# A change to a kernel

A Trainium2 kernel in raw Bass. Each change is traced through the code before it is run; then its result is given, and at the end why.

## The inputs

From the reference program:

~~~python
kernel_name = 'mk_adaln_ffn_d2_seqx_r4_3d198b'
~~~

The reference program's inputs, by name, type and shape:

~~~text
x: float32 [32, 64, 1024]
cond_128: float32 [32, 128]
fside_S_0: float32 [64]
L0_cond_W0: float32 [128, 128]
L0_cond_b0: float32 [128]
L0_cond_W1: float32 [128, 128]
L0_cond_b1: float32 [128]
L0_cond_W2: float32 [128, 8]
L0_cond_b2: float32 [8]
L0_cond_weight: float32 [8, 64, 64, 1]
L0_cond_bias_k: float32 [8, 64]
L0_ffn_weight: float32 [1024, 1024]
L0_ffn_bias: float32 [1024]
L0_ffn_gate_w: float32 [8, 1024]
L0_ffn_in_channel_scale: float32 [8, 1024]
L0_ffn_out_channel_scale: float32 [8, 1024]
L1_cond_weight: float32 [64, 16, 9]
L1_cond_c_weight: float32 [64, 128]
L1_ffn_W: float32 [1024, 1024]
L1_ffn_b: float32 [1024]
L1_ffn_Wq: float32 [256, 1024]
L1_ffn_Wk: float32 [256, 1024]
L1_ffn_A: float32 [8, 16, 1024]
L1_ffn_Bm: float32 [8, 1024, 16]
~~~

## The kernel

This version passes the check below. Parts that the changes do not touch are left out, as marked.

~~~python
from contextlib import ExitStack
import concourse.bass as bass
from concourse import mybir
F32 = mybir.dt.float32
F32R = mybir.dt.float32r
ALU = mybir.AluOpType
ACT = mybir.ActivationFunctionType
AX = mybir.AxisListType
P = 128
B, S, H = 32, 64, 1024
TILES = B * S // P
PAIRS = TILES // 2
L8 = H // P
HALF = 512
E = 8
K8 = 8
R = 16
DK = 32
GROUPS, CG, TAPS = 4, 16, 9
NBG = 2 * GROUPS
NB = P + 1
# ... lines 22 to 25 left out
EP = 32
C_W0, C_CT, C_B0, C_B1 = 0, 128, 160, 161
C_W1, C_W2, C_CW = 162, 290, 298
C_GATE, C_ID, C_SEL = 362, 618, 746
# ... lines 30 to 35 left out
R_HALF, R_TILE, R_END = 136, 264, 392
def adaln_ffn_kernel(nc, x, consts, rows, mix, wsign, scales, bias0, toep, wearly, wlate, bm, bias1, out):
    x1_dram = nc.dram_tensor("x1_scratch", (TILES * P, H), F32, kind="Internal").ap()
    rows_dram = nc.dram_tensor("token_rows_scratch", (2, B, S), F32, kind="Internal").ap()
# ... lines 40 to 42 left out
    with ctx:
        def sb(name, shape, dt=F32):
            return ctx.enter_context(nc.sbuf_tensor(name, shape, dt))
        def sem(name):
            return ctx.enter_context(nc.semaphore(name))
        def sems(name):
            return [sem(f"{name}{p}") for p in range(2)]
        cst = sb("cst", [P, C_END])
        rws = sb("rws", [64, R_END])
# ... lines 52 to 58 stand in the diff
        parts = sb("parts", [P, 2, 2, L8, P], F32R)
        y_t = sb("y_t", [P, 2, L8, P])
# ... lines 61 to 68 stand in the diff
        row_bc = sb("row_bc", [P, 2, P])
        routing = sb("routing", [P, P])
        routing_hi = sb("routing_hi", [P, P], F32R)
        routing_t = sb("routing_t", [P, P], F32R)
        gate = sb("gate", [P, 64])
        logits_t = sb("logits_t", [P, P])
        qk = sb("qk", [P, 2, NQK // 2])
        wh = sb("wh", [P, NA])
        wh_t = sb("wh_t", [P, 2, P], F32R)
        hid = sb("hid", [P, 2, B])
        att = sb("att", [B, 64])
        att_t = sb("att_t", [K8, B])
# ... lines 81 to 91 stand in the diff
        ident = cst[:, C_ID:C_ID + P]
        bank = [ctx.enter_context(nc.psum_tensor(f"bank{k}", [P, HALF], F32)) for k in range(8)]
        consts_loaded = [sem(f"consts_loaded{k}") for k in range(3)]
        rows_loaded = sem("rows_loaded")
        mix_loaded = sem("mix_loaded")
        scales_loaded = sem("scales_loaded")
        bias0_loaded = sem("bias0_loaded")
        bias1_loaded = sem("bias1_loaded")
        x_loaded = sems("x_loaded")
        x_again_loaded = sems("x_again_loaded")
        aggb_loaded = sems("aggb_loaded")
        ctx_loaded = sems("ctx_loaded")
# ... lines 104 to 122 left out
        sign_loaded = [sem(f"sign_loaded{c}") for c in range(L8)]
# ... lines 124 to 128 left out
        y_done = sem("y_done")
# ... lines 130 to 142 left out
        u_ready = sem("u_ready")
        u_hi = sem("u_hi")
        u_lo = sem("u_lo")
        ffn0_done = sem("ffn0_done")
        out_scale_ready = sem("out_scale_ready")
        scaled = sem("scaled")
        xb_ready = sem("xb_ready")
        x1_ready = sem("x1_ready")
        x1_stored = sems("x1_stored")
# ... lines 152 to 158 stand in the diff
        qk_done = sem("qk_done")
        k_copied = sem("k_copied")
        qk_mult = sem("qk_mult")
        scores_ready = sem("scores_ready")
        score_max = sem("score_max")
        score_exp = sem("score_exp")
        score_rcp = sem("score_rcp")
        weights_ready = sem("weights_ready")
        wh_ready = sem("wh_ready")
# ... lines 168 to 171 left out
        band_loaded = sem("band_loaded")
# ... lines 173 to 183 left out
        def _(sp):
            def load_x(i, p):
                sp.dma_start(xs[:, p, :], tile_rows(x, 2 * i + p)).then_inc(x_loaded[p], 16)
            def load_row(row, i, p, loaded):
                src = row[0:1, bass.ds((2 * i + p) * P, P)]
                sp.dma_start(row_bc[:, p, :], src.broadcast_to([P, P])).then_inc(loaded[p], 16)
            def load_stage(p, src, n):
                sp.dma_start(stage[:, p, 0:n], src).then_inc(stage_loaded[p], 16)
            def load_consts(k, lo, hi):
                sp.dma_start(cst[:, lo:hi], consts[:, lo:hi]).then_inc(consts_loaded[k], 16)
# ... lines 194 to 205 left out
            for c in range(4, L8):
# ... lines 207 to 213 left out
            def load_again(i, p):
                sp.dma_start(resid[:, p, :], tile_rows(x, 2 * i + p)).then_inc(x_again_loaded[p], 16)
# ... lines 216 to 218 left out
            sp.dma_start(bias_bc[:, :], bias0.broadcast_to([P, H])).then_inc(bias0_loaded, 16)
            load_next(1, 1, 4)
            for p in range(2):
                sp.wait_ge(signs_ready, 7 + p)
                load_again(0, p)
            late_pairs = wlate.rearrange("q (k c) n -> k q (c n)", c=2)
            load_stage(1, bm, H)
            load_stage(0, wearly[:, 0, :], NW)
# ... lines 227 to 233 stand in the diff
            def replace_x1(i, p):
                store_x1(i, p)
                sp.wait_ge(x1_stored[p], 16 * (i + 1))
                load_again(i + 1, p)
            def next_chunk(i):
                sp.wait_ge(stage_hi[0], i + 1)
                sp.wait_ge(stage_lo[0], i + 1)
                load_stage(0, wearly[:, bass.ds(i + 1, 1), :].rearrange("p a n -> p (a n)"), NW)
            with sp.Fori(0, PAIRS - 3) as i:
                load_next(i + 2, 1, 4 * i + 8)
                replace_x1(i, 0)
                next_chunk(i)
# ... lines 246 to 278 stand in the diff
            store_x1(last, 0)
            store_x1(last, 1)
            def load_resid(i, p):
                sp.dma_start(resid[:, p, :], tile_rows(x1_dram, 2 * i + p)).then_inc(resid_loaded[p], 16)
            for p in range(2):
                sp.wait_ge(x1_stored[p], 16 * PAIRS)
                load_resid(0, p)
            def store_out(i, p, both):
                sp.wait_ge(out_ready, both)
                sp.dma_start(tile_rows(out, 2 * i + p), resid[:, p, :]).then_inc(out_stored[p], 16)
            with sp.Fori(0, PAIRS - 1) as i:
# ... lines 290 to 296 stand in the diff
                    load_resid(i + 1, p)
            store_out(last, 0, 4 * last + 2)
            for h in range(2):
                sp.wait_ge(out_ready, 4 * last + 3 + h)
                cols = slice(h * HALF, (h + 1) * HALF)
                sp.dma_start(tile_rows(out, TILES - 1)[:, cols], resid[:, 1, cols]).then_inc(out_stored[1], 16)
            for p in range(2):
                sp.wait_ge(out_stored[p], 16 * (PAIRS + p))
        @block.tensor
        def _(pe):
            mm = nc.tensor.matmul
            pe.wait_ge(consts_loaded[0], 16)
            mm(bank[0][:, 0:B], cst[:, C_W0:C_W0 + P], cst[:, C_CT:C_CT + B], start=True, stop=True).then_inc(mlp_done, 1)
            pe.wait_ge(consts_loaded[1], 16)
            pe.wait_ge(mlp_act, 1)
            mm(bank[0][:, B:2 * B], cst[:, C_W1:C_W1 + P], hid[:, 0, :], start=True, stop=True).then_inc(mlp_done, 1)
            pe.wait_ge(mlp_act, 2)
            mm(bank[2][0:B, 0:K8], hid[:, 1, :], cst[:, C_W2:C_W2 + K8], start=True, stop=True).then_inc(mlp_done, 1)
            mm(bank[7][0:B, 0:S], cst[:, C_CT:C_CT + B], cst[:, C_CW:C_CW + S], start=True, stop=True).then_inc(ctx_done, 1)
            pe.wait_ge(consts_loaded[2], 16)
            pe.wait_ge(att_tiled, 1)
            mm(bank[2][:, 0:P], rws[0:B, R_HALF:R_HALF + P], wh[0:B, :], start=True, stop=True).then_inc(att_spread, 1)
            pe.wait_ge(att_step, 4)
            nc.tensor.transpose(bank[3][0:K8, 0:B], att[:, 32:32 + K8], ident[0:B, 0:B]).then_inc(att_turned, 1)
            bias_k = rws[0:K8, R_BK:R_BK + S]
            def first_rows(p):
                pe.wait_ge(att_rep_ready, p + 1)
                for b in range(2 * p, 2 * p + 2):
                    last = mm(bank[4 + 2 * p][:, b * S:(b + 1) * S], att_rep[:, b, :], bias_k, start=True, stop=True)
# ... lines 326 to 328 left out
            mm(bank[5][0:B, 0:S], att_t[:, :], bias_k, start=True, stop=True).then_inc(aggb_done, 1)
# ... lines 330 to 332 left out
            def product_y(i, p):
                for c in range(L8):
                    for b in range(2):
                        for g in range(2):
                            at = c * P + g * S
                            rows = slice(b * S, (b + 1) * S)
                            made = mm(bank[b][g * S:(g + 1) * S, c * S:(c + 1) * S], xs[rows, p, at:at + S],
                                      agg[rows, p, :], start=True, stop=True)
                        if c == L8 - 1:
                            made.then_inc(y_done, 1)
            def product_logits(i, p, first_tile=False):
# ... lines 344 to 346 left out
                for c in range(L8):
                    at = slice(EP * (c % 4), EP * (c % 4) + EP)
                    made = mm(bank[2][at, 0:P], cst[:, C_GATE + c * EP:C_GATE + (c + 1) * EP], y_t[:, p, c, :],
                              start=(c < 4), stop=(c >= 4))
                made.then_inc(logits_made, 1)
            def sum_logits(i, p, first_tile=False):
# ... lines 353 to 355 left out
                mm(bank[2][:, 0:E], logits_t[:, :], cst[:, C_SEL:C_SEL + E], start=True, stop=True).then_inc(logits_done, 1)
# ... lines 357 to 361 left out
            def product_scales(i, p, first_tile=False, copied=1):
# ... lines 363 to 366 left out
                for c in range(4):
                    for h in range(2):
                        rows = slice(32 * h, 32 * h + 32)
                        made = mm(bank[2 + h][:, c * P:(c + 1) * P], scale_w[rows, c * P:(c + 1) * P],
                                  routing_t[rows, :], start=True, stop=True)
                        if c == 3:
                            made.then_inc(in_scale_done, 1)
                    if c < 2:
                        rows = slice(64 + 32 * c, 96 + 32 * c)
                        mm(bank[6 + c][:, :], routing_t[rows, :], scale_w[rows, :], start=True,
                           stop=True).then_inc(out_scale_done, 1)
            def ffn0_step(i, p, k, first_tile=False):
# ... lines 379 to 387 left out
                last = mm(bank[4 + h][:, :], parts[:, p, a, c, :], signs[:, c, h * HALF:(h + 1) * HALF],
# ... lines 389 to 401 left out
            def period0(i, p, one, two=None, three=None):
                for k in range(32):
                    if k == TURN_AT:
                        turn_routing(*one)
                    if k == BLOCK_AT:
                        if three:
                            inputs_of_y(*three)
                        if two:
                            product_logits(*two)
                        if three:
                            product_y(*three)
                        product_scales(*one, copied=2 if two else 1)
                    if k == SUM_AT and two:
                        sum_logits(*two)
                    ffn0_step(i, p, k)
# ... lines 417 to 432 left out
                    sum_logits(1, 0)
                ffn0_step(0, 0, k, True)
            period0(0, 1, (1, 0), (1, 1), (2, 0))
            with pe.Fori(1, PAIRS - 2) as i:
                period0(i, 0, (i, 1), (i + 1, 0), (i + 1, 1))
                period0(i, 1, (i + 1, 0), (i + 1, 1), (i + 2, 0))
            last_i = PAIRS - 1
            period0(last_i - 1, 0, (last_i - 1, 1), (last_i, 0), (last_i, 1))
# ... lines 441 to 468 stand in the diff
                return mm(dst, parts[:, p, a, c, :], w(b, c), start=(k == 0), stop=(close and k == 23))
            def period1(i, p, ni, q, late_ready=None):
                pe.wait_ge(z_hi, 4 * i + 2 * p + 2)
                pe.wait_ge(z_lo, 4 * i + 2 * p + 2)
                for h in range(2):
                    for k in range(24):
                        if late_ready and h == 0 and k == 21:
                            pe.wait_ge(stage_hi[0], 8)
                            pe.wait_ge(stage_lo[0], 8)
                        if h == 1 and k == 12 and ni is not None:
                            inputs_of_conv(ni, q)
                            if late_ready:
                                pe.wait_ge(out_scale_ready, 2 * TILES)
                            else:
                                pe.wait_ge(out_ready, 4 * i + 2 * p)
# ... lines 484 to 490 stand in the diff
                for k in range(24):
                    z_step(o[0][:, :], lambda b, c: early[:, b, c, 2 * NH:NW], p, k, False)
                pe.wait_ge(wh_ready, 2 * i + p + 1)
                nc.tensor.transpose(bank[3][:, NH:NH + P], wh[:, :], ident).then_inc(wh_turned, 1)
                if late_ready:
                    pe.wait_ge(late_hi, 4)
                    pe.wait_ge(late_lo, 4)
                def add_lora(h):
                    for k, (a, b) in enumerate(PRODUCTS):
                        last = mm(o[h][:, :], wh_t[:, a, :], lora[:, b, h * HALF:(h + 1) * HALF],
# ... lines 501 to 513 left out
            pe.wait_ge(z_biased, 2)
            pe.wait_ge(u_ready, 2 * TILES)
            period1(0, 0, 0, 1, True)
            def gates(i, p):
                pe.wait_ge(qk_mult, 2 * i + p)
                pe.wait_ge(z_biased, 4 * i + 2 * p + 2)
# ... lines 520 to 533 left out
        def _(act):
            do = nc.scalar.activation
            act.dma_start(rws[:, :], rows).then_inc(rows_loaded, 16)
            act.dma_start(mix_w[:, :, :], mix).then_inc(mix_loaded, 16)
# ... lines 538 to 542 left out
            do(att[:, 16:16 + K8], att[:, 0:K8], ACT.Exp, bias=att[:, 8:9], accum_out=att[:, 9:10]).then_inc(att_exp, 1)
            act.wait_ge(att_turned, 1)
            def repeat_first(p):
                pair = bank[3][0:K8, 2 * p:2 * p + 2].rearrange("k (b a) -> k b a", a=1)
                do(att_rep[:, 2 * p:2 * p + 2, :], pair.broadcast_to([K8, 2, P]), ACT.Copy).then_inc(att_rep_ready, 1)
            def copy_first(p):
                act.wait_ge(first_rows_done, p + 1)
                do(row_bc[:, p, :], bank[4 + 2 * p][:, p * P:(p + 1) * P], ACT.Copy).then_inc(first_rows_ready, 1)
            repeat_first(0)
            do(att_t[:, :], bank[3][0:K8, 0:B], ACT.Copy).then_inc(att_t_ready, 1)
# ... lines 553 to 569 left out
            def spread_routing(i, p):
                act.wait_ge(gate_rcp, 2 * i + p + 1)
                do(routing[:, :].rearrange("p (a e) -> p a e", e=E),
                   gate[:, 8:16].rearrange("p (a e) -> p a e", a=1).broadcast_to([P, P // E, E]), ACT.Copy,
# ... lines 574 to 577 left out
            def round_parts(i, p, src, ready, done, cols, halves=(0, 1)):
                for h in halves:
                    act.wait_ge(ready, 4 * i + 2 * p + h + 1)
                    do(cols(parts[:, p, 0], h), cols(src, h), ACT.Copy).then_inc(done, 1)
            by_block = lambda a, h: a[:, 4 * h:4 * h + 4, :]
            by_token = lambda a, h: a[:, :, 64 * h:64 * h + 64]
# ... lines 584 to 588 left out
            def round_stage(p, n, loaded, dst):
                act.wait_ge(stage_loaded[p], loaded)
                do(dst, stage[:, p, 0:n], ACT.Copy).then_inc(stage_hi[p], 1)
            def round_u(i, p, fresh=False):
                if not fresh:
                    act.wait_ge(ffn0_done, 4 * i + 2 * p - 2)
                round_parts(i, p, y_t[:, p], u_ready, u_hi, by_block)
# ... lines 596 to 603 left out
            for c in range(5, L8):
# ... lines 605 to 610 left out
            act.wait_ge(signs_ready, L8)
# ... lines 612 to 618 left out
            def period0(i, p, one, two=None, chunk=None):
                if one:
                    round_routing(*one)
                copy_out_scale(i, p, 1)
                if chunk is not None:
                    round_stage(0, NW, (chunk + 1) * 16, early[:, 0, bass.ds(chunk, 1), :].rearrange("p a n -> p (a n)"))
                if two:
                    copy_logits(*two)
                if one:
                    round_u(*one)
                if two:
                    gate_exps(*two)
                    spread_routing(*two)
                if one:
                    copy_out_scale(*one, 0)
            period0(0, 1, (1, 0), (1, 1), 0)
            with act.Fori(1, PAIRS - 1) as i:
                period0(i, 0, (i, 1), (i + 1, 0))
                period0(i, 1, (i + 1, 0), (i + 1, 1), i)
# ... lines 638 to 644 stand in the diff
                act.wait_ge(late_loaded[k], 16)
                do(wlate_s[:, 0, 2 * k:2 * k + 2, :].rearrange("p c n -> p (c n)"), late_src[k],
                   ACT.Copy).then_inc(late_hi, 1)
            def period1(i, p, ni, q):
                nq, n0 = NQK // 2, NH - NQK // 2
                act.wait_ge(qk_done, 4 * i + 2 * p + 1)
                do(qk[:, 0, 0:n0], bank[2][:, nq:NH], ACT.Copy).then_inc(k_copied, 1)
                act.wait_ge(qk_done, 4 * i + 2 * p + 2)
                do(qk[:, 0, n0:nq], bank[3][:, 0:nq - n0], ACT.Copy).then_inc(k_copied, 1)
                act.wait_ge(score_max, 4 * i + 2 * p + 2)
# ... lines 655 to 665 stand in the diff
            last = PAIRS - 1
            period1(last, 0, last, 1)
            period1(last, 1, None, None)
        @block.vector
        def _(dve):
            v = nc.vector
            v.memset(raw[0:64, :, :, 0:1], 0.0).then_inc(pads_zeroed, 1)
            v.memset(raw[64:128, :, :, P:NB], 0.0).then_inc(pads_zeroed, 1)
            dve.wait_ge(rows_loaded, 16)
            dve.wait_ge(mlp_done, 3)
            v.tensor_tensor(att[:, 0:K8], bank[2][0:B, 0:K8], rws[0:B, R_B2:R_B2 + K8], ALU.add).then_inc(att_step, 1)
            dve.wait_ge(att_step, 1)
            v.tensor_reduce(att[:, 8:9], att[:, 0:K8], AX.X, ALU.max, negate=True).then_inc(att_step, 1)
# ... lines 679 to 681 left out
            v.scalar_tensor_tensor(att_tiles, att[:, 16:16 + K8].rearrange("b (t k) -> b t k", t=1).broadcast_to([B, TILES, K8]),
                                   att[:, 10:11], rws[0:B, R_TILE:R_TILE + P].rearrange("b (t k) -> b t k", t=TILES),
                                   ALU.mult, ALU.mult).then_inc(att_tiled, 1)
            v.tensor_scalar(att[:, 32:32 + K8], att[:, 16:16 + K8], att[:, 10:11], None, ALU.mult).then_inc(att_step, 1)
            dve.wait_ge(att_spread, 1)
            v.tensor_copy(att_bc[:, :, :].rearrange("p t k -> p (t k)"), bank[2][:, 0:P]).then_inc(att_bc_ready, 1)
            def mix_kernels(i, p, first_tile=False):
# ... lines 689 to 691 left out
                v.tensor_tensor(weighted[:, :, :], mix_w[:, :, :], att_bc[:, bass.ds(t, 1), :].broadcast_to([P, S, K8]),
                                ALU.mult).then_inc(agg_weighted, 1)
                dve.wait_ge(agg_weighted, t + 1)
                v.tensor_reduce(agg[:, p, :], weighted[:, :, :], AX.X, ALU.add).then_inc(agg_ready, 1)
# ... lines 696 to 699 left out
            v.tensor_tensor(tok_rows[:, 1, :], bank[7][0:B, 0:S], rws[0:B, R_FS:R_FS + S], ALU.add).then_inc(tok_rows_ready, 1)
            mix_kernels(0, 1)
            dve.wait_ge(aggb_done, 1)
            v.tensor_copy(tok_rows[:, 0, :], bank[5][0:B, 0:S]).then_inc(tok_rows_ready, 1)
            def add_mix_bias(i, p, first_tiles=False):
# ... lines 705 to 709 left out
                for b in range(2):
                    dve.wait_ge(y_done, 4 * i + 2 * p + b + 1)
                    tokens = slice(b * S, (b + 1) * S)
                    v.tensor_tensor(y_t[:, p, :, tokens], bank[b][:, :].rearrange("p (c t) -> p c t", c=L8),
                                    row_bc[:, p:p + 1, tokens].broadcast_to([P, L8, S]), ALU.add).then_inc(y_biased, 1)
# ... lines 715 to 720 left out
            def split_routing(i, p):
                dve.wait_ge(routing_rounded, 2 * i + p + 1)
                v.scalar_tensor_tensor(routing_t[:, :], routing_hi[:, :].bitcast(F32), cst[:, C_RLO:C_RLO + 1],
                                       bank[3][:, 0:P], ALU.mult, ALU.add).then_inc(routing_split, 1)
            def scale_in(i, p):
                for h in range(2):
                    dve.wait_ge(in_scale_done, 4 * i + 2 * p + h + 1)
                    y_h = y_t[:, p, 4 * h:4 * h + 4, :]
                    v.tensor_tensor(y_h, bank[2 + h][:, :].rearrange("p (c t) -> p c t", c=4), y_h,
                                    ALU.mult).then_inc(u_ready, 1)
            def take_rest(i, p, src, rounded, done, cols, halves=(0, 1)):
                for h in halves:
                    dve.wait_ge(rounded, 4 * i + 2 * p + h + 1)
                    v.tensor_tensor(cols(parts[:, p, 1], h), cols(src, h), cols(parts[:, p, 0], h).bitcast(F32),
                                    ALU.subtract).then_inc(done, 1)
            def scale_out(i, p, h):
# ... lines 737 to 739 left out
                v.tensor_tensor(o, bank[4 + h][:, :], o, ALU.mult).then_inc(scaled, 1)
            by_block = lambda a, h: a[:, 4 * h:4 * h + 4, :]
            by_token = lambda a, h: a[:, :, 64 * h:64 * h + 64]
            def rest_of_u(i, p, h):
                take_rest(i, p, y_t[:, p], u_hi, u_lo, by_block, (h,))
            add_mix_bias(0, 0, True)
            dve.wait_ge(scale_hi, 1)
            v.scalar_tensor_tensor(scale_w[:, :], bias_bc[:, 0:HALF], cst[:, C_SLO:C_SLO + 1], scale_w[:, :].bitcast(F32),
                                   ALU.mult, ALU.add).then_inc(scale_ready, 1)
# ... lines 749 to 758 left out
            mix_kernels(1, 1)
            add_mix_bias(1, 0)
            split_routing(0, 1)
            scale_out(0, 0, 0)
            scale_in(0, 1)
            rest_of_u(0, 1, 0)
            route_max(1, 0)
            rest_of_u(0, 1, 1)
# ... lines 767 to 777 stand in the diff
                if two:
                    route_max(*two)
                rest_of_u(*one, 1)
                if two:
                    route_sum(*two)
# ... lines 783 to 813 stand in the diff
                cols = slice(2 * k, 2 * k + 2)
                hi, lo = (wlate_s[:, a, cols, :].rearrange("p c n -> p (c n)") for a in range(2))
                v.tensor_tensor(lo, late_src[k], hi.bitcast(F32), ALU.subtract).then_inc(late_lo, 1)
            rest_of_late(1)
            rest_of_late(3)
            def period1(i, p, ni, q):
                t1 = 2 * i + p + 1
                dve.wait_ge(k_copied, 2 * t1)
                v.tensor_tensor(qk[:, 1, :], bank[2][:, 0:NQK // 2], qk[:, 0, :], ALU.mult).then_inc(qk_mult, 1)
                dve.wait_ge(qk_mult, t1)
                v.tensor_reduce(gate[:, 24:32], qk[:, 1, :].rearrange("p (e d) -> p e d", e=E), AX.X,
                                ALU.add).then_inc(scores_ready, 1)
                dve.wait_ge(scores_ready, t1)
                v.tensor_reduce(gate[:, 5:6], gate[:, 24:32], AX.X, ALU.max, negate=True).then_inc(score_max, 1)
                dve.wait_ge(score_max, 2 * t1 - 1)
                v.tensor_scalar(gate[:, 2:3], gate[:, 5:6], float(DK) ** -0.5, None, ALU.mult).then_inc(score_max, 1)
                dve.wait_ge(score_exp, t1)
                v.reciprocal(gate[:, 6:7], gate[:, 3:4]).then_inc(score_rcp, 1)
                dve.wait_ge(score_rcp, t1)
                w = gate[:, 16:24].rearrange("p (e a) -> p e a", a=1).broadcast_to([P, E, R])
                v.scalar_tensor_tensor(wh[:, :].rearrange("p (e r) -> p e r", e=E), w, gate[:, 6:7],
# ... lines 835 to 848 stand in the diff
                    o = resid[:, p, h * HALF:(h + 1) * HALF]
                    v.tensor_tensor(o, bank[4 + 2 * p + h][:, :], o, ALU.add).then_inc(out_ready, 1)
            with dve.Fori(0, PAIRS - 1) as i:
                period1(i, 0, i, 1)
                period1(i, 1, i + 1, 0)
            period1(last, 0, last, 1)
            period1(last, 1, None, None)
        @block.gpsimd
        def _(pool):
            g = nc.gpsimd
            def add_bias0(i, p):
                pool.wait_ge(x_again_loaded[p], 16 * (i + 1))
                g.tensor_tensor(resid[:, p, :], resid[:, p, :], bias_bc[:, :], ALU.add).then_inc(xb_ready, 2)
            def make_x1(i, p, h):
                pool.wait_ge(xb_ready, 4 * i + 2 * p + 2)
                pool.wait_ge(scaled, 4 * i + 2 * p + h + 1)
                cols = slice(h * HALF, (h + 1) * HALF)
                g.tensor_tensor(resid[:, p, cols], os_sb[:, cols], resid[:, p, cols], ALU.add).then_inc(x1_ready, 1)
            def rest_of_stage(p, n, rounded, dst, hi):
                pool.wait_ge(stage_hi[p], rounded)
                g.tensor_tensor(dst, stage[:, p, 0:n], hi.bitcast(F32), ALU.subtract).then_inc(stage_lo[p], 1)
            def split_chunk(chunk):
                hi, lo = (early[:, a, bass.ds(chunk, 1), :].rearrange("p a n -> p (a n)") for a in range(2))
                rest_of_stage(0, NW, chunk + 1, lo, hi)
            def period0(before, now, chunk=None):
                make_x1(*before, 1)
                add_bias0(*now)
                if chunk is not None:
                    split_chunk(chunk)
                make_x1(*now, 0)
# ... lines 879 to 882 left out
            period0((0, 0), (0, 1), 0)
            rest_of_stage(1, H, 1, lora[:, 1, :], lora[:, 0, :])
            with pool.Fori(1, PAIRS - 1) as i:
                period0((i - 1, 1), (i, 0))
                period0((i, 0), (i, 1), i)
            last = PAIRS - 1
            period0((last - 1, 1), (last, 0))
            make_x1(last, 0, 1)
            pool.wait_ge(z_lo, 2)
            split_chunk(last)
            add_bias0(last, 1)
            make_x1(last, 1, 0)
            make_x1(last, 1, 1)
            for k in (0, 2):
                pool.wait_ge(late_hi, k + 1)
                hi, lo = (wlate_s[:, a, 2 * k:2 * k + 2, :].rearrange("p c n -> p (c n)") for a in range(2))
                g.tensor_tensor(lo, late_src[k], hi.bitcast(F32), ALU.subtract).then_inc(late_lo, 1)
            pool.wait_ge(bias1_loaded, 16)
# ... lines 901 to 909 stand in the diff
def lay_out(a):
    import numpy as np
    f = {k: np.asarray(v) for k, v in a.items()}
    z = lambda *s: np.zeros(s, np.float32)
    perm = lambda w, axis: np.moveaxis(np.moveaxis(w, axis, -1).reshape(*np.moveaxis(w, axis, -1).shape[:-1], P, L8)
                                       .swapaxes(-1, -2).reshape(np.moveaxis(w, axis, -1).shape), -1, axis)
    turned = lambda w: w.reshape(w.shape[0], P, L8).transpose(1, 2, 0)
    consts = z(P, C_END)
    consts[:, C_W0:C_W0 + P] = f["L0_cond_W0"]
    consts[:, C_W1:C_W1 + P] = f["L0_cond_W1"]
    consts[:, C_W2:C_W2 + K8] = f["L0_cond_W2"]
    consts[:, C_CW:C_CW + S] = f["L1_cond_c_weight"].T
# ... lines 922 to 924 left out
    consts[:, C_GATE:C_ID].reshape(P, L8, EP)[:, :, 0:E] = turned(f["L0_ffn_gate_w"])
    consts[:, C_SEL:C_SEL + E] = np.arange(P)[:, None] % EP == np.arange(E)[None]
    consts[:, C_ID:C_ID + P] = np.eye(P, dtype=np.float32)
    rows = z(64, R_END)
    rows[0:B, R_B2:R_B2 + K8] = f["L0_cond_b2"]
    rows[0:B, R_FS:R_FS + S] = f["fside_S_0"]
    rows[0:K8, R_BK:R_BK + S] = f["L0_cond_bias_k"]
    consts[:, C_RLO] = -((np.arange(P) // (2 * E)) % 2)
    consts[:, C_SLO] = (np.arange(P) // E) % 2
    consts[:, C_SSG] = 1 - 2 * consts[:, C_SLO]
    batch = np.arange(B)[:, None]
    rows[0:B, R_HALF:R_HALF + P] = batch % 2 == np.arange(P)[None] // S
    rows[0:B, R_TILE:R_TILE + P] = batch // 2 == np.arange(P)[None] // K8
    mix = np.tile(f["L0_cond_weight"].reshape(K8, S, S).transpose(2, 1, 0), (2, 1, 1))
    scales = np.concatenate([np.tile(perm(f[name], 1)[:, h * HALF:(h + 1) * HALF], (4, 1))
                             for name in ("L0_ffn_in_channel_scale", "L0_ffn_out_channel_scale") for h in range(2)])
    wsign = turned(perm(f["L0_ffn_weight"], 0))
    cw = f["L1_cond_weight"].reshape(GROUPS, CG, CG, TAPS)
    toep = z(2, L8, CG, GROUPS, L8, CG)
    for l in range(L8):
# ... lines 945 to 951 stand in the diff
    bm = perm(f["L1_ffn_Bm"], 1).transpose(0, 2, 1).reshape(NA, H)
    return dict(x=perm(f["x"], 2).reshape(TILES * P, H), consts=consts, rows=rows, mix=mix, wsign=wsign,
                scales=scales, bias0=perm(f["L0_ffn_bias"], 0)[None], toep=toep, wearly=wearly,
                wlate=w1[:, :, HALF:], bm=bm, bias1=perm(f["L1_ffn_b"], 0)[None])
def kernel(**inputs):
    import numpy as np
    import concourse.bacc as bacc
    from concourse.bass_utils import run_bass_kernel_spmd
# ... lines 960 to 962 left out
    for name in _INS:
        a = np.ascontiguousarray(given[name])
        arrays[f"in_{name}"] = a
        args.append(nc.dram_tensor(f"in_{name}", a.shape, mybir.dt.from_np(a.dtype), kind="ExternalInput").ap())
    out = nc.dram_tensor("out_tokens", (TILES * P, H), F32, kind="ExternalOutput").ap()
# ... lines 968 to 970 left out
    return got.reshape(B, S, L8, P).swapaxes(2, 3).reshape(B, S, H)
~~~

## The check

Each version is built for the chip and then run in the instruction-level simulator with its race detector on. The run must end, and the outputs must be finite and agree with the reference within bounds. A version can fail by a data race, a semaphore race, a deadlock, NaN or inf, wrong values, a read of memory that it has not written, or a refusal by the build. The simulator fills memory that was never written with NaN and refuses most reads of bytes that still belong to an earlier tile.

## Change 1, to the kernel above

~~~diff
--- before.py
+++ after.py
@@ -52,7 +52,7 @@
         late = sb("late", [P, 2 * L8 * HALF], F32R)
         early = sb("early", [P, 2, L8, NW], F32R)
         lora = sb("lora", [P, 2, H], F32R)
-        band = sb("band", [P, 2 * GROUPS, P])
+        band = sb("band", [P, 4, GROUPS, S])
         late_raw = sb("late_raw", [P, 2, H])
         stage = sb("stage", [P, 2, NW])
         scale_w = sb("scale_w", [P, HALF], F32R)
@@ -61,8 +61,8 @@
         work = sb("work", [P, 3, H])
         xs = sb("xs", [P, 2, H])
         raw = sb("raw", [P, 2, NBG, NB])
-        mix_w = sb("mix_w", [P, S, K8])
-        weighted = sb("weighted", [P, S, K8])
+        raw_turned = sb("raw_turned", [P, 2, NBG, P])
+        mixes = sb("mixes", [P, 2, S, K8])
         agg = sb("agg", [P, 2, S])
         att_bc = sb("att_bc", [P, TILES, K8])
         bias_bc = sb("bias_bc", [P, H])
@@ -81,11 +81,14 @@
         tok_rows = sb("tok_rows", [B, 2, S])
         signs = late[:, :].rearrange("p (c n) -> p c n", c=L8)
         wlate_s = late[:, :].rearrange("p (a c n) -> p a c n", a=2, c=L8)
+        mix_w, weighted = mixes[:, 0, :, :], mixes[:, 1, :, :]
         z_t = y_t[:, 0, :, :]
+        steps_in = xs[:, 1, :].rearrange("p (n q) -> p n q", n=NBG)
+        pairs_in = mixes[:, :, :, :].rearrange("p a s k -> p (a s k)").rearrange("p (n q) -> p n q", n=NBG)
         os_sb = work[:, 0, :]
         resid = work[:, 1:3, :]
         sign_src = [stage[:, 0, 0:H], stage[:, 1, 0:H], late_raw[:, 0, :], late_raw[:, 1, :], os_sb,
-                    band[:, :, :].rearrange("p a n -> p (a n)"), resid[:, 0, :], resid[:, 1, :]]
+                    band[:, :, :, :].rearrange("p a g n -> p (a g n)"), resid[:, 0, :], resid[:, 1, :]]
         att_tiles = wh[0:B, :].rearrange("b (t k) -> b t k", t=TILES)
         att_rep = qk[0:K8, :, :].rearrange("k a n -> k (a n)").rearrange("k (b r) -> k b r", b=4)
         late_src = [late_raw[:, 0, :], late_raw[:, 1, :], stage[:, 1, 0:H], xs[:, 0, :]]
@@ -152,7 +155,9 @@
         pads_zeroed = sem("pads_zeroed")
         raw_loaded = sems("raw_loaded")
         conv_done = sem("conv_done")
-        conv_halved = sem("conv_halved")
+        conv_partial = sem("conv_partial")
+        conv_in_ready = sem("conv_in_ready")
+        band_made = sem("band_made")
         z_biased = sem("z_biased")
         z_hi = sem("z_hi")
         z_lo = sem("z_lo")
@@ -227,7 +232,7 @@
             load_next(2, 0, 6)
             for k in range(2):
                 sp.dma_start(late_raw[:, k, :], late_pairs[k]).then_inc(late_loaded[k], 16)
-            sp.dma_start(band[:, :, :].rearrange("p a n -> p (a n)"), toep).then_inc(band_loaded, 16)
+            sp.dma_start(band[:, :, :, :].rearrange("p a g n -> p (a g n)"), toep).then_inc(band_loaded, 16)
             def store_x1(i, p):
                 sp.wait_ge(x1_ready, 4 * i + 2 * p + 2)
                 sp.dma_start(tile_rows(x1_dram, 2 * i + p), resid[:, p, :]).then_inc(x1_stored[p], 16)
@@ -246,33 +251,38 @@
                 load_next(i + 3, 0, 4 * i + 10)
                 replace_x1(i, 1)
             late_i, last = PAIRS - 3, PAIRS - 1
-            def load_raw(i, p):
+            def load_raw(i, p, turned):
                 sp.wait_ge(x1_stored[p], 16 * (i + 1))
                 src = tile_rows(x1_dram, 2 * i + p).rearrange("(n c) (l q) -> l c n q", c=CG, l=L8)
                 half = L8 // 2
                 for lo in range(2):
                     for l in range(half):
-                        part = (lo * half + l) * CG
+                        part = slice((lo * half + l) * CG, (lo * half + l + 1) * CG)
                         at = 1 - lo
-                        sp.dma_start(raw[part:part + CG, p, :, at:at + P],
-                                     src[(1 - lo) * half + l]).then_inc(raw_loaded[p], 16)
+                        if turned:
+                            dst, l_in = raw_turned[part, p, :, :], lo * half + l
+                        else:
+                            dst, l_in = raw[part, p, :, at:at + P], (1 - lo) * half + l
+                        sp.dma_start(dst, src[l_in]).then_inc(raw_loaded[p], 16)
             load_next(last, 1, 4 * late_i + 8)
             sp.wait_ge(pads_zeroed, 2)
-            load_raw(0, 0)
+            load_raw(0, 0, False)
             replace_x1(late_i, 0)
             next_chunk(late_i)
+            load_raw(0, 0, True)
             replace_x1(late_i, 1)
             sp.wait_ge(stage_hi[1], 1)
             sp.wait_ge(stage_lo[1], 1)
             sp.dma_start(stage[:, 1, 0:H], late_pairs[2]).then_inc(late_loaded[2], 16)
             sp.wait_ge(y_done, 2 * TILES - 2)
             sp.dma_start(xs[:, 0, :], late_pairs[3]).then_inc(late_loaded[3], 16)
+            load_raw(0, 1, False)
             for p in range(2):
                 sp.wait_ge(y_biased, 4 * last + 2 * p + 2)
                 load_row(ctx_row, 0, p, ctx_loaded)
             replace_x1(last - 1, 0)
             next_chunk(last - 1)
-            load_raw(0, 1)
+            load_raw(0, 1, True)
             replace_x1(last - 1, 1)
             sp.wait_ge(xb_ready, 2 * TILES)
             sp.dma_start(bias_bc[:, :], bias1.broadcast_to([P, H])).then_inc(bias1_loaded, 16)
@@ -290,7 +300,8 @@
                 for p in range(2):
                     both = 4 * i + 2 * p + 2
                     sp.wait_ge(z_biased, both)
-                    load_raw(i + 1, p)
+                    load_raw(i + 1, p, False)
+                    load_raw(i + 1, p, True)
                     load_row(ctx_row, i + 1, p, ctx_loaded)
                     store_out(i, p, both)
                     sp.wait_ge(out_stored[p], 16 * (i + 1))
@@ -441,28 +452,25 @@
             period0(last_i - 1, 1, (last_i, 0), (last_i, 1))
             period0(last_i, 0, (last_i, 1))
             def inputs_of_conv(i, p):
-                pe.wait_ge(raw_loaded[p], (i + 1) * (16 * L8))
-            def product_conv(p, other):
-                low, high = slice(0, S), slice(S, P)
-                steps = ((low, 1, slice(0, P)), (high, 0, slice(0, P)), (low, 0, low), (high, 1, high))
+                pe.wait_ge(conv_in_ready, 6 * i + 3 * p + 3)
+            def product_conv(other):
+                into = ((bank[0], bank[1]), (bank[other], bank[other + 1]))
                 for n in range(NBG):
-                    for k, (rows, s, cols) in enumerate(steps):
-                        into = (bank[n // 4], bank[other + n // 4])[k % 2]
-                        at = (n % 4) * P
-                        for g in range(2):
-                            last = mm(into[g * S:(g + 1) * S, at + cols.start:at + cols.stop],
-                                      raw[rows, p, n, s + g * S:s + (g + 1) * S],
-                                      band[rows, s * GROUPS + n % 4, cols], start=(k < 2), stop=(k >= 2))
-                        if n % 4 == 3 and k >= 2:
-                            last.then_inc(conv_done, 1)
+                    for a, src in enumerate((steps_in, pairs_in)):
+                        for r in range(2):
+                            rows = slice(r * S, (r + 1) * S)
+                            for g in range(2):
+                                last = mm(into[a][r][g * S:(g + 1) * S, n * S:(n + 1) * S],
+                                          src[rows, n, g * S:(g + 1) * S], band[rows, a, n % 4, :], start=True, stop=True)
+                            if n == NBG - 1 and a == 1:
+                                last.then_inc(conv_done, 1)
             for k in range(32):
                 if k == CONV0_AT:
                     pe.wait_ge(y_biased, 2 * TILES)
-                    pe.wait_ge(band_loaded, 16)
-                    pe.wait_ge(pads_zeroed, 2)
+                    pe.wait_ge(band_made, 5)
                     pe.wait_ge(u_ready, 2 * TILES)
                     inputs_of_conv(0, 0)
-                    product_conv(0, 2)
+                    product_conv(2)
                 ffn0_step(last_i, 1, k)
             def z_step(dst, w, p, k, close=True):
                 c, (a, b) = k // 3, PRODUCTS[k % 3]
@@ -484,7 +492,7 @@
                         last = z_step(bank[2 + h][:, 0:NH], lambda b, c: early[:, b, c, h * NH:(h + 1) * NH], p, k)
                     last.then_inc(qk_done, 1)
                 if ni is not None:
-                    product_conv(q, 4 + 2 * q)
+                    product_conv(4 + 2 * q)
                 if late_ready:
                     pe.wait_ge(scaled, 2 * TILES)
                 o = [bank[4 + 2 * p], bank[5 + 2 * p]]
@@ -638,7 +646,7 @@
             last = PAIRS - 1
             period0(last, 0, (last, 1))
             act.wait_ge(ffn0_done, 2 * TILES - 2)
-            round_parts(0, 0, z_t, z_biased, z_hi, by_token)
+            round_parts(0, 0, z_t, z_biased, z_hi, by_block)
             period0(last, 1, None, None, last)
             act.wait_ge(ffn0_done, 2 * TILES)
             for k in range(4):
@@ -655,11 +663,11 @@
                 do(gate[:, 16:24], gate[:, 24:32], ACT.Exp, bias=gate[:, 2:3], scale=float(DK) ** -0.5,
                    accum_out=gate[:, 3:4]).then_inc(score_exp, 1)
                 if ni is not None:
-                    round_parts(ni, q, z_t, z_biased, z_hi, by_token, (0,))
+                    round_parts(ni, q, z_t, z_biased, z_hi, by_block, (0,))
                 act.wait_ge(wh_turned, 2 * i + p + 1)
                 do(wh_t[:, 0, :], bank[3][:, NH:NH + P], ACT.Copy).then_inc(wh_hi, 1)
                 if ni is not None:
-                    round_parts(ni, q, z_t, z_biased, z_hi, by_token, (1,))
+                    round_parts(ni, q, z_t, z_biased, z_hi, by_block, (1,))
             with act.Fori(0, PAIRS - 1) as i:
                 period1(i, 0, i, 1)
                 period1(i, 1, i + 1, 0)
@@ -767,11 +775,36 @@
             route_sum(1, 0)
             add_mix_bias(1, 1)
             mix_kernels(2, 0)
-            def period0(i, p, before, one, two=None, three=None, four=None):
+            def add_context(i, p, other):
+                dve.wait_ge(ctx_loaded[p], 16 * (i + 1))
+                dve.wait_ge(z_lo, 4 * i + 2 * p)
+                dve.wait_ge(conv_done, 4 * i + 2 * p + 2)
+                by_group = lambda made: made[:, :].rearrange("p (n l c) -> p n l c", n=NBG, l=4)
+                first, second = (z_t[:, 4 * h:4 * h + 4, :].rearrange("p l (n c) -> p n l c", c=CG) for h in range(2))
+                add = row_bc[:, p:p + 1, :].rearrange("p l (n c) -> p n l c", c=CG).broadcast_to([P, NBG, 4, CG])
+                steps = 6 * i + 3 * p
+                v.tensor_tensor(first, by_group(bank[other]), add, ALU.add).then_inc(conv_partial, 1)
+                dve.wait_ge(conv_partial, steps + 1)
+                v.tensor_tensor(second, first, by_group(bank[1]), ALU.subtract).then_inc(conv_partial, 1)
+                v.tensor_tensor(first, by_group(bank[0]), first, ALU.add).then_inc(conv_partial, 1)
+                dve.wait_ge(conv_partial, steps + 3)
+                v.tensor_tensor(first, by_group(bank[other + 1]), first, ALU.add).then_inc(z_biased, 1)
+                v.tensor_tensor(second, second, by_group(bank[other + 1]), ALU.subtract).then_inc(z_biased, 1)
+            def conv_inputs(p):
+                low, high = slice(0, S), slice(S, P)
+                v.tensor_tensor(steps_in, raw[:, p, :, 0:P], raw[:, p, :, 1:NB], ALU.subtract).then_inc(conv_in_ready, 1)
+                v.tensor_tensor(pairs_in[low], raw[low, p, :, 1:NB], raw_turned[low, p], ALU.add).then_inc(conv_in_ready, 1)
+                v.tensor_tensor(pairs_in[high], raw_turned[high, p], raw[high, p, :, 0:P], ALU.subtract).then_inc(conv_in_ready, 1)
+            def period0(i, p, before, one, two=None, three=None, four=None, conv=False):
                 scale_out(*before, 1)
                 split_routing(*one)
                 if four:
                     mix_kernels(*four)
+                if conv:
+                    dve.wait_ge(raw_loaded[0], 32 * L8)
+                    dve.wait_ge(pads_zeroed, 2)
+                    dve.wait_ge(y_done, 2 * TILES)
+                    conv_inputs(0)
                 scale_out(i, p, 0)
                 scale_in(*one)
                 rest_of_u(*one, 0)
@@ -783,31 +816,29 @@
                 if three:
                     add_mix_bias(*three)
             period0(0, 1, (0, 0), (1, 0), (1, 1), (2, 0), (2, 1))
+            dve.wait_ge(band_loaded, 16)
+            low, high = slice(0, S), slice(S, P)
+            v.tensor_tensor(band[:, 1], band[:, 1], band[:, 3], ALU.add).then_inc(band_made, 1)
+            v.tensor_scalar(band[:, 2], band[:, 2], 0.5, None, ALU.mult).then_inc(band_made, 1)
+            dve.wait_ge(band_made, 2)
+            v.tensor_scalar(band[:, 1], band[:, 1], 0.5, None, ALU.mult).then_inc(band_made, 1)
+            dve.wait_ge(band_made, 3)
+            v.tensor_tensor(band[low, 1], band[low, 1], band[low, 2], ALU.add).then_inc(band_made, 1)
+            v.tensor_tensor(band[high, 1], band[high, 1], band[high, 2], ALU.subtract).then_inc(band_made, 1)
             with dve.Fori(1, PAIRS - 2) as i:
                 period0(i, 0, (i - 1, 1), (i, 1), (i + 1, 0), (i + 1, 1), (i + 2, 0))
                 period0(i, 1, (i, 0), (i + 1, 0), (i + 1, 1), (i + 2, 0), (i + 2, 1))
             last = PAIRS - 1
             period0(last - 1, 0, (last - 2, 1), (last - 1, 1), (last, 0), (last, 1))
             period0(last - 1, 1, (last - 1, 0), (last, 0), (last, 1))
-            period0(last, 0, (last - 1, 1), (last, 1))
+            period0(last, 0, (last - 1, 1), (last, 1), conv=True)
             scale_out(last, 0, 1)
-            def add_context(i, p, other, halves=(0, 1)):
-                dve.wait_ge(ctx_loaded[p], 16 * (i + 1))
-                dve.wait_ge(z_lo, 4 * i + 2 * p)
-                by_group = lambda made: made[:, :].rearrange("p (n l c) -> p n l c", n=4, l=L8)
-                for h in halves:
-                    zt = z_t[:, :, 64 * h:64 * h + 64].rearrange("p l (n c) -> p n l c", c=CG)
-                    add = row_bc[:, p:p + 1, 64 * h:64 * h + 64].rearrange("p l (n c) -> p n l c", c=CG)
-                    dve.wait_ge(conv_done, 8 * i + 4 * p + 2 * h + 1)
-                    v.tensor_tensor(zt, by_group(bank[h]), add.broadcast_to([P, 4, L8, CG]),
-                                    ALU.add).then_inc(conv_halved, 1)
-                    dve.wait_ge(conv_done, 8 * i + 4 * p + 2 * h + 2)
-                    dve.wait_ge(conv_halved, 4 * i + 2 * p + h + 1)
-                    v.tensor_tensor(zt, by_group(bank[other + h]), zt, ALU.add).then_inc(z_biased, 1)
             dve.wait_ge(u_lo, 2 * TILES)
             add_context(0, 0, 2)
-            take_rest(0, 0, z_t, z_hi, z_lo, by_token)
+            take_rest(0, 0, z_t, z_hi, z_lo, by_block)
             scale_out(last, 1, 0)
+            dve.wait_ge(raw_loaded[1], 32 * L8)
+            conv_inputs(1)
             scale_out(last, 1, 1)
             def rest_of_late(k):
                 dve.wait_ge(late_hi, k + 1)
@@ -835,14 +866,13 @@
                                        bank[3][:, NH - NA:NH].rearrange("p (e r) -> p e r", e=E),
                                        ALU.mult, ALU.mult).then_inc(wh_ready, 1)
                 if ni is not None:
-                    add_context(ni, q, 4 + 2 * q, (0,))
+                    add_context(ni, q, 4 + 2 * q)
                 dve.wait_ge(wh_hi, t1)
                 v.tensor_tensor(wh_t[:, 1, :], bank[3][:, NH:NH + P], wh_t[:, 0, :].bitcast(F32),
                                 ALU.subtract).then_inc(wh_lo, 1)
                 if ni is not None:
-                    take_rest(ni, q, z_t, z_hi, z_lo, by_token, (0,))
-                    add_context(ni, q, 4 + 2 * q, (1,))
-                    take_rest(ni, q, z_t, z_hi, z_lo, by_token, (1,))
+                    take_rest(ni, q, z_t, z_hi, z_lo, by_block, (0,))
+                    take_rest(ni, q, z_t, z_hi, z_lo, by_block, (1,))
                 dve.wait_ge(resid_ready, t1)
                 for h in range(2):
                     dve.wait_ge(ffn1_done, 4 * i + 2 * p + h + 1)
@@ -901,9 +931,21 @@
             def add_bias1(i, p):
                 pool.wait_ge(resid_loaded[p], 16 * (i + 1))
                 g.tensor_tensor(resid[:, p, :], resid[:, p, :], bias_bc[:, :], ALU.add).then_inc(resid_ready, 1)
+            def conv_inputs(i, p):
+                pool.wait_ge(conv_done, 4 * i + 2 * p)
+                pool.wait_ge(raw_loaded[p], (i + 1) * (32 * L8))
+                low, high = slice(0, S), slice(S, P)
+                done = 6 * i + 3 * p
+                g.tensor_tensor(steps_in, raw[:, p, :, 0:P], raw[:, p, :, 1:NB], ALU.subtract).then_inc(conv_in_ready, 1)
+                pool.wait_ge(conv_in_ready, done + 1)
+                g.tensor_tensor(pairs_in[low], raw[low, p, :, 1:NB], raw_turned[low, p], ALU.add).then_inc(conv_in_ready, 1)
+                pool.wait_ge(conv_in_ready, done + 2)
+                g.tensor_tensor(pairs_in[high], raw_turned[high, p], raw[high, p, :, 0:P], ALU.subtract).then_inc(conv_in_ready, 1)
+                pool.wait_ge(conv_in_ready, done + 3)
             with pool.Fori(0, PAIRS - 1) as i:
                 for p in range(2):
                     add_bias1(i, p)
+                    conv_inputs(i + 1, p)
             add_bias1(last, 0)
             add_bias1(last, 1)
 _INS = ["x", "consts", "rows", "mix", "wsign", "scales", "bias0", "toep", "wearly", "wlate", "bm", "bias1"]
@@ -945,7 +987,8 @@
         for k in range(TAPS):
             m = l + k
             toep[m // L8, m % L8, :, :, l, :] = cw[:, :, :, k].transpose(2, 0, 1)
-    toep = toep.transpose(1, 2, 0, 3, 4, 5).reshape(P, 2 * GROUPS * P)
+    tap_block = [toep[j // 2, 4 * (j % 2):4 * (j % 2) + 4, :, :, 0:4, :].reshape(S, GROUPS * S) for j in range(3)]
+    toep = np.concatenate([np.concatenate([tap_block[0], tap_block[2]])] + [np.tile(b, (2, 1)) for b in tap_block], axis=1)
     w1 = turned(perm(f["L1_ffn_W"], 0))
     wearly = np.concatenate([turned(f["L1_ffn_Wq"]), turned(f["L1_ffn_Wk"]),
                              turned(f["L1_ffn_A"].reshape(NA, H)), w1[:, :, 0:HALF]], axis=2)
~~~

### Trace

1. Hunks in order.
 - `band` becomes [P,4,GROUPS,S], still 1024 floats. `raw_turned` is new (2048 floats). `mixes` merges `mix_w` and `weighted`.
 - Views: `steps_in` on `xs[:,1]`, `pairs_in` on `mixes`.
 - Semaphores: `conv_halved` goes; `conv_partial`, `conv_in_ready`, `band_made` come.
 - SP: `load_raw` has two forms, 8 DMAs each, on `raw_loaded[p]`.
 - PE: `product_conv` does four products into banks 0, 1, other, other+1, with `conv_done` +2 per tile.
 - ACT: z is rounded `by_block`.
 - DVE: new `add_context`, `conv_inputs`, band preparation. Pool: `conv_inputs(i+1, p)`.
 - `lay_out`: new toep columns.

2. Is the algebra right? The old code gives `raw[low, j]` = l 4..7 at q=j-1 and `raw[high, j]` = l 0..3 at q=j. Call the four input blocks X0=raw[low,q], X1=raw[high,q], X2=raw[low,q+1], X3=raw[high,q+1]. With tap blocks T0..T2, Y0 = T0X0+T1X1+T2X2 and Y1 = T0X1+T1X2+T2X3.
 `steps_in` is X0-X2 on low rows and X1-X3 on high rows. `raw_turned` uses `l_in = lo * half + l`, so low rows hold X1 and high rows X2; `pairs_in` is X2+X1 low and X2-X1 high.
 `tap_block[j]` is (4,16,4,4,16) reshaped to (64,256). band[:,0] is T0 over T2; slots 1..3 are T0, T1, T2 on both halves. DVE turns slot 1 into (T0+T2)/2, then adds T1/2 low and subtracts it high.
 Products: bank0=m1, bank1=m4, other=m2, other+1=m3. `add_context` forms first=m2+ctx, second=first-m4, first+=m1, first+=m3, second-=m3. That is Y0=m1+m2+m3 and Y1=m2-m3-m4, the correct identity.

3. Shapes. n runs 0..7 with columns n*64, filling 512 of a bank, and `by_group` reads (n l c) = 8*4*16 = 512. `n % 4` picks the group as before. The context view [P,8,1,16] broadcasts to [P,8,4,16]. `steps_in` and `pairs_in` are both [128,8,128].

4. PE legality: do two row tiles meet in one bank? `into[a][r]` ties row half r to its own bank: rows 0-63 go to bank 0 or other, rows 64-127 to bank 1 or other+1. The Trainium skill, "PSUM — Partial Sum Buffer", says different row tiles must not write one bank × quadrant together; here they do not. Every product has `start=True, stop=True`, so nothing relies on bits that another start clears.

5. `conv_done`: at n=7, a=1, each r increments once. Tile (0,0) ends at 2, (0,1) at 4, (7,1) at 32; DVE waits `4 * i + 2 * p + 2`. Matmuls complete in order, so the last increment covers all four banks.

6. First trip, DVE inputs. `period0(last, 0, ..., conv=True)` waits `raw_loaded[0]` at 32*8=256: 8+8 DMAs of 16, the full total. `pads_zeroed` 2 covers the zero columns.
 Are xs[:,1] and mixes free? `y_done` 2*16=32 means PE has read every x tile and every agg. The last `mix_kernels` is four=(i+2,1) at i=5, tile (7,1). PE's use of agg follows its reduce, so `mix_w` and `weighted` have no later reader. `late_src[3]` uses xs[:,0], a different slot.

7. Does that wait deadlock? SP reaches `load_raw(0, 0, True)` after `replace_x1(5, 0)` (x1_ready 22) and `next_chunk(5)` (stage counts 6). Chunk 5 is rounded in ACT period (5,1) and split in Pool's (5,1), both before DVE's (7,0).
 For tile (0,1), `load_raw(0, 1, True)` follows `replace_x1(6, 0)`, which needs x1_ready 26, and `next_chunk(6)`. DVE's scale_out(6,0,1) ran in period (6,1), earlier. The y_biased 30 and 32 waits are met by `add_mix_bias(7,0)` in DVE's (5,1) and `add_mix_bias(7,1)` in DVE's (6,0). It closes.

8. Band. `band_loaded` is now waited by DVE after period0(0,1). SP issues it after `load_next(2, 0, 6)`, whose argument would be y_biased 6, tiles up to (1,0); that body is left out, but DVE has already brought y_biased to 6 in `add_mix_bias(1,0)`. The waits 2 and 3 separate each read from its write; PE waits 5. Both SBUF inputs start on the same partition, 0 or 64, so the different-quadrant hang in the skill's VectorE page does not arise.

9. `add_context` hazards. Op 1 writes first; `conv_partial` steps+1 is waited. Op 2 reads first and op 3 overwrites it with no wait between: a race? VectorE is strict FIFO, and the skill says a following op does not start until the pipe empties; its stale-data warning is for read-after-write. On that argument a later write likely does not overtake op 2's reads. Op 4 and op 5 follow `steps + 3`. Each op has one PSUM input, so the one-PSUM-operand rule holds. Three increments per tile match `6 * i + 3 * p`.

10. z order. The first z_biased marks l 0..3 final, the second l 4..7, and `by_block` reads exactly these halves. PE's next bank 0/1 writes come after z_hi and z_lo reach 4i+2p+2, after both z_biased. `add_context` waits z_lo 4i+2p, so older z readers are finished.

11. `conv_in_ready` has two incrementing engines; can a wait be met wrongly? DVE takes it to 3, then to 6 only after `add_context(0,0)` saw conv_done 2, hence after PE passed 3. Pool's first trip, conv_inputs(1,0), waits `conv_done` 4, after PE passed 6. Its own waits are 7, 8, 9. For (1,1) it waits conv_done 6, after PE passed 9. Last: (7,1) ends at 48, and PE waits 6*7+3+3=48. All ordered.

12. Pool loop liveness. conv_inputs(1,0) needs raw_loaded[0] 512; SP loads after z_biased 2, before `store_out(0,0)`. add_bias1(0,1) sits behind it and feeds out_ready 3 and 4. conv_done 4 comes from period1(0,0), which needs only 6 on conv_in_ready. Middle, (4,0): conv_done 16 from period1(3,0), raw loaded after z_biased 14. No cycle. SP rewrites raw and raw_turned after z_biased, which implies conv_done and therefore the input reads. Pool operands are all SBUF, each core on its own partitions.

13. DVE period1: `add_context` is moved whole before `wh_hi`. PE issues product_conv before its `wh_ready` wait and DVE increments wh_ready earlier, so conv_done arrives. ACT's first rounding needs only z_biased.

14. Space. Floats: late 8192, early 18432 (NW=1152 from 256+256+128+512), parts 4096, work 3072, stage 2304, raw 2064; lora, late_raw, xs, y_t and raw_turned 2048 each; band, mixes, bias_bc 1024 each; cst about 757, scale_w and qk 512 each, rws 392, routing trio 384, row_bc and wh_t 256 each, agg, att_bc, logits_t, wh, tok_rows 128 each, gate, hid, att 64 each, att_t 32. The sum is about 55405, or 221,620 bytes, against 229,376 active. With the 16 KiB scratch reserved the limit would be about 212,800, but the earlier version already needs about 213,428, so that reserve cannot be whole here. The builder lines are left out; 7.7 KB remains under the active size.

15. Forecast. No fault is found; the residual risk is the unseen space limit. The riskiest new access is overwriting xs[:,1] and mixes, closed by `dve.wait_ge(y_done, 2 * TILES)` and then by `pool.wait_ge(conv_done, 4 * i + 2 * p)`. A pass is expected.

Verdict before the run: it passes the check (chance of passing: 85 in 100).

### Result

The version passed the check. It also gave the right result on a Trainium2 chip.

## Why change 1 passed

A near version failed with a data race:

~~~text
RaceCondition: Serialization hazard (Pool instruction with Q7 core 4 reading SBUF partitions 64-79 then Pool instruction with Q7 core 0 reading SBUF partitions 64-79): the earlier instruction is Pool instruction #66 and engine Pool is only synchronized with Pool instructions through #62 when the current instruction issues; two Q7 cores both reading, or both writing, the same 16 SBUF partitions at the same time can corrupt data and hang the Pool engine (seen on trn2 hardware). Make the Pool engine wait for the earlier instruction's completion before it issues the current one.
Earlier instruction:
[cut]
~~~

From that version to this one:

~~~diff
--- before.py
+++ after.py
@@ -936,7 +936,11 @@
                 pool.wait_ge(raw_loaded[p], (i + 1) * (32 * L8))
                 low, high = slice(0, S), slice(S, P)
+                done = 6 * i + 3 * p
                 g.tensor_tensor(steps_in, raw[:, p, :, 0:P], raw[:, p, :, 1:NB], ALU.subtract).then_inc(conv_in_ready, 1)
+                pool.wait_ge(conv_in_ready, done + 1)
                 g.tensor_tensor(pairs_in[low], raw[low, p, :, 1:NB], raw_turned[low, p], ALU.add).then_inc(conv_in_ready, 1)
+                pool.wait_ge(conv_in_ready, done + 2)
                 g.tensor_tensor(pairs_in[high], raw_turned[high, p], raw[high, p, :, 0:P], ALU.subtract).then_inc(conv_in_ready, 1)
+                pool.wait_ge(conv_in_ready, done + 3)
             with pool.Fori(0, PAIRS - 1) as i:
                 for p in range(2):
~~~

The place most easily broken is the Pool `conv_inputs`, three instructions on two start partitions. By the settled rule and the message, Q7 cores are counted from the operand's start. `steps_in` starts at 0 with 128 rows, so core 4 has partitions 64-79; `pairs_in[high]` starts at 64, so core 0 has them. Two cores reading the same 16 partitions at once is the hazard.

The near version lacked all three waits. Its message names core 4 and then core 0 on 64-79. The pair is likely the `steps_in` subtraction and `pairs_in[high]`; `[low]` has only 64 rows and so no core 4 share.

`pool.wait_ge(conv_in_ready, done + 1)` holds the later two until the first completes. Since each core's queue is FIFO, that also covers the preceding `add_bias1`. `done + 3` guards the reverse order: `[high]` before the next full-height `add_bias1`. `[low]` and `[high]` share no partitions, so `done + 2` separates no such pair.

The waits are exact: Pool's first trip has `done` = 6 and waits 7, 8, 9, after DVE's six increments. The algebra, bank split and buffer reuse also hold.

The trace in hindsight. Step 11 counted the deciding waits, 7, 8, 9, but only for semaphore order; the core hazard they prevent was never raised. Step 12 is false: "each core on its own partitions". In `pairs_in[high]` core 0 takes 64-79, which core 4 takes in `steps_in`. Step 9 is false where it says "a following op does not start until the pipe empties": the Trainium skill adds that a next op that is not held starts earlier. Its write-after-read pair nevertheless passed.

Step 14's total recounts to 221,620 bytes, and the build settles the space doubt. Step 8 rested on the left-out body of `load_next`. Step 15 ranked buffer reuse as riskiest and missed the Pool core overlap.

To carry over. When consecutive Pool instructions use operands with different start partitions, map Q7 cores from each start and check that a completion wait separates any two that put different cores on the same 16 partitions.
